# A change to a kernel

A Trainium2 kernel in raw Bass. Each change is traced through the code before it is run; then its result is given, and at the end why.

## The inputs

The reference program's inputs, by name, type and shape:

~~~text
L0_attn_x: float32 [4, 1024, 128]
L0_attn_log_A_real: float32 [128, 64]
L0_attn_A_imag: float32 [128, 64]
L0_attn_C_re: float32 [128, 64]
L0_attn_C_im: float32 [128, 64]
L0_attn_log_dt: float32 [128]
L0_attn_D: float32 [128]
L0_attn_ln_w: float32 [128]
L0_attn_ln_b: float32 [128]
L0_ffn_Wg: float32 [8, 128]
L0_ffn_W1: float32 [8, 341, 128]
L0_ffn_W2: float32 [8, 341, 128]
L0_ffn_W3: float32 [8, 128, 341]
L1_attn_W_query: float32 [128, 128]
L1_attn_W_key: float32 [128, 128]
L1_attn_W_value: float32 [128, 128]
L1_ffn_Wg: float32 [128, 8]
L1_ffn_bg: float32 [8]
L1_ffn_Wt: float32 [128, 1]
L1_ffn_bt: float32 [1]
L1_ffn_W1: float32 [8, 128, 512]
L1_ffn_b1: float32 [8, 512]
L1_ffn_W2: float32 [8, 512, 128]
L1_ffn_b2: float32 [8, 128]
~~~

## The kernel

This version passes the check below. Parts that the changes do not touch are left out, as marked.

~~~python
import math
from contextlib import ExitStack
import numpy as np
import concourse.bass as bass
from concourse import mybir
F32 = mybir.dt.float32
F32R = mybir.dt.float32r
ALU = mybir.AluOpType
ACT = mybir.ActivationFunctionType
AX = mybir.AxisListType
B, L, H = 4, 1024, 128
N = 64
P = 128
G = L // P
W = B * P
E = 8
HID0 = 341
J0 = -(-HID0 // P)
HID1 = 512
J1 = HID1 // P
LN_EPS = 1e-5
THRESHOLD = 0.125
T = G * B
NC = (2 * B * L - E) // W + E
WA, WC = 2 * HID0, 2 * HID0 + J0 * P
assert NC % 2 == 1
GW = 10
UN1 = E * J1
QKV, GATE1 = 2 * E * HID1, 2 * E * HID1 + 3 * P
STAGES = 4
SCALE = float(1.0 / np.sqrt(np.float32(H)))
LO = 32
LAGS = 2 * LO
HH = H // 2
CH = 16
KC = HH // CH
C = 512
CT = C // P
M = C // P
ME = M - 1
MAGIC = 1.5 * 2.0 ** 23
MAGIC_13 = 1.5 * 2.0 ** 10
TWO_PI = 6.283185
# ... lines 44 to 49 left out
    def __init__(self, sem):
        self.sem, self.n = sem, 0
    def mark(self, instruction):
        instruction.then_inc(self.sem, 1)
        self.n += 1
        return self.n
def program(nc, x, state_params, log_dt, skip, ln_w, ln_b, wg0, w0, lag_row,
            dft_fwd, dft_inv, wqkv, wg1, gate_bias, w1_1, b1, w2_1, b2, out):
    ctx = ExitStack()
    with ctx:
        def sb(name, shape, dt=F32):
            return ctx.enter_context(nc.sbuf_tensor(name, shape, dt))
        def sem(name):
            return ctx.enter_context(nc.semaphore(name))
        kernel_dram = nc.dram_tensor("kernel_dram", (H, LO, LO), F32).ap()
        gates_dram = nc.dram_tensor("gates_dram", (T, E, P), F32).ap()
        x_slots = nc.dram_tensor("x_slots", (NC * W, H), F32).ap()
        y_slots = nc.dram_tensor("y_slots", (NC * W, H), F32).ap()
        x_hat_dram = nc.dram_tensor("x_hat_dram", (ME, 4, P, W), F32).ap()
        WCOLS = 2 * E * HID1 + 3 * P + GW + 6
        w_hi = sb("w_hi", [P, WCOLS], F32R)
        w_lo = sb("w_lo", [P, WCOLS], F32R)
        xn = sb("xn", [P, G, W])
        acc = sb("acc", [P, G, W])
        gate2 = sb("gate2", [P, 2, T])
        slot = sb("slot", [P, 2, T], mybir.dt.int32)
# ... lines 76 to 89 left out
        def tmp(name, shape, dt=F32):
            return phase.enter_context(nc.sbuf_tensor(name, shape, dt))
# ... lines 92 to 101 left out
        before = tmp("before", [P, P])
# ... lines 103 to 112 left out
        k_out = tmp("k_out", [LO, 2, 2, CH, LO])
        fwd0 = acc[:].rearrange("p (t r) w -> p t r w", r=2)
        tk = kc[:, 0].rearrange("p a b c -> p (a b c)")
        phase.close()
# ... lines 117 to 131 left out
        xs = tmp("xs", [P, 2, W])
        xn1 = tmp("xn1", [P, 2, W])
        z = tmp("z", [P, M, 2, 2, W])
        fwd = tmp("fwd", [P, CT, 2, C])
        prod = tmp("prod", [P, 8, W])
        vec_rows = tmp("vec_rows", [P, 3, P])
        k_nat = prod[:, 0:2].rearrange("p a b -> p (a b)")
        k_t = xn1[:].rearrange("p a b -> p (a b)").rearrange("p (t h) -> p t h", h=P)
        phase.close()
        phase = ExitStack()
# ... lines 142 to 165 left out
        ps = ctx.enter_context(nc.psum_tensor("ps", [P, 8, W], F32))
# ... lines 167 to 211 left out
        y_stored = [sem(f"y_stored{i}") for i in range(2)]
        rows_back = [sem(f"rows_back{g}") for g in range(G)]
        first_scaled = sem("first_scaled")
        second_scaled = sem("second_scaled")
        x_joined = sem("x_joined")
        second_joined = sem("second_joined")
        norm1_ready = sem("norm1_ready")
        norm2_ready = sem("norm2_ready")
# ... lines 220 to 227 left out
        k_t_copied = sem("k_t_copied")
        khat_mm = sem("khat_mm")
        khat_copied = sem("khat_copied")
        khat_ready = sem("khat_ready")
# ... lines 232 to 237 left out
        products_done = sem("products_done")
        z_ready = sem("z_ready")
        wst1_in = [sem(f"wst1_in{i}") for i in range(STAGES)]
        w1_hi_done = sem("w1_hi_done")
# ... lines 242 to 270 left out
        pt_done = sem("pt_done")
        pt_hi_done = sem("pt_hi_done")
        pt_lo_done = sem("pt_lo_done")
        pv_done = sem("pv_done")
        pv_copied = sem("pv_copied")
        up1_done = sem("up1_done")
        hid1_done = sem("hid1_done")
        hid1_lo_done = sem("hid1_lo_done")
        expert1_done = sem("expert1_done")
        part1_done = sem("part1_done")
        join1_done = sem("join1_done")
        gate1_in0 = sem("gate1_in0")
        gate1_in1 = sem("gate1_in1")
        gate1_in2 = sem("gate1_in2")
        gate1_in3 = sem("gate1_in3")
        final_done = sem("final_done")
        added_done = sem("added_done")
        stored = [sem(f"stored{n}") for n in range(2)]
        gate1_in = [gate1_in0, gate1_in1, gate1_in2, gate1_in3]
        xs_in = [xs_in0, xs_in1]
        block = ctx.enter_context(nc.Block())
        def all_chunks(engine, body):
            body(0, 0, 0)
            with engine.Fori(0, (NC - 3) // 2) as i:
                body(i * 2 + 1, i, 1)
                body(i * 2 + 2, i + 1, 0)
            body(NC - 2, (NC - 2) // 2, 1)
            body(NC - 1, (NC - 1) // 2, 0)
        is_first = lambda q: isinstance(q, int) and q == 0
        is_last = lambda q: isinstance(q, int) and q == NC - 1
        y_parts = ps[:, 4:6].rearrange("p a (t i c) -> p (a t) i c", t=2, i=2)
        k_bank = lambda c: 6 - 2 * (c % 2)
        width0 = lambda j: min(P, HID0 - j * P)
        pieces1 = [(wqkv, lambda a: a.rearrange("p (k e) -> p k e", k=3), QKV, 3 * P), (wg1, lambda a: a, GATE1, GW)]
        for e in range(E):
            pieces1.append((w1_1[e], lambda a: a, e * HID1, HID1))
            pieces1.append((w2_1[e].rearrange("(j f) d -> f j d", j=J1), lambda a: a.rearrange("p (j d) -> p j d", j=J1),
                            E * HID1 + e * HID1, HID1))
        def qkv_piece(m):
            if m < 4:
                return 0, m
            b, i = divmod(m - 4, 6)
            return (b, 4 + i) if i < 2 else (b + 1, i - 2)
        def qkv_after(n):
            m = 4 + 6 * (n // G) + n % G - 1
            return m if 1 <= n % G <= 6 and m < 6 * B else None
        def qkv_dst(m, q, k, v):
            b, i = qkv_piece(m)
            half = slice((i % 2) * C, (i % 2 + 1) * C)
            return q[:, b % 2, half] if i < 2 else k[:, half] if i < 4 else v[:, 4 * (i - 4):4 * (i - 3)]
        def qkv_src(m):
            bank = ps[:, (7, 4, 5, 2)[m] if m < 4 else 7]
            return bank if qkv_piece(m)[1] < 4 else bank.rearrange("p (t e) -> p t e", t=4)
        def turned_dst(pt, n, a):
            return pt[:, n // 2 % 2, 4 * a:4 * a + 4, (n % 2) * P:(n % 2 + 1) * P]
        def turned_src(a):
            return ps[:, 4 + a].rearrange("p (t j) -> p t j", t=4)
        @block.sync
        def _(sp):
            for g in range(G):
                sp.dma_start(xn[:, g, :].rearrange("p (b h) -> p b h", b=B),
# ... lines 332 to 341 left out
            def clear(n):
                a, b_ = blanks[n]
                sp.dma_start(blank[:, a:b_], zeros[:].unsqueeze(1).broadcast_to((P, b_ - a, W))).then_inc(zeros_out, 16)
# ... lines 345 to 357 left out
            def w_load(q, s):
                e = sp.value_load(expert_of[0:1, bass.ds(q, 1)], min_val=0, max_val=E - 1)
                sp.dma_start(wraw[:, s], w0[bass.ds(e, 1)].rearrange("a p w -> p (a w)")).then_inc(wraw_in[s], 16)
            def k_store(c):
                sp.wait_ge(k_copied, 2 * c + 2)
                for half in range(2):
                    heads = half * HH + c * CH
                    sp.dma_start(kernel_dram[heads:heads + CH].rearrange("j m n -> m j n"),
                                 k_out[:, c % 2, half]).then_inc(k_stored[c % 2], 16)
# ... lines 367 to 374 left out
            for c in range(1, KC - 1):
                k_store(c)
            rows_of = lambda a, q: a[bass.ds(q * W, W)].rearrange("(p t) h -> p t h", t=4)
            def x_load(q, s):
                sp.dma_start(xc[:, s], rows_of(x_slots, q)).then_inc(xc_in[s], 16)
# ... lines 380 to 384 left out
            def y_store(q, s):
                sp.wait_ge(y_copied, q + 1)
                sp.dma_start(rows_of(y_slots, q), yo[:, s]).then_inc(y_stored[s], 16)
            def chunk_loads(q, k, s):
                if not (isinstance(q, int) and q + 2 >= NC):
# ... lines 390 to 421 left out
            def gate1_load(g, e):
                src = gates_dram[bass.ds(g * B, B), e, :].partition_broadcast(P)
                sp.dma_start(gate_row1[:, e % 4, :].rearrange("p (b t) -> p b t", b=B), src).then_inc(gate1_in[e % 4], 16)
            for e in range(4):
                gate1_load(0, e)
            def gate1_loads(g, last):
                for e in range(E):
                    sp.wait_ge(part1_done, g * E + e + 1)
                    if e < 4:
                        gate1_load(g, e + 4)
                    elif not last:
                        gate1_load(g + 1, e - 4)
                    if last and e < G - 1:
                        store(e)
            def store(g):
                sp.wait_ge(added_done, g + 1)
                sp.dma_start(out[:, g * P:(g + 1) * P, :].rearrange("b p h -> p b h"),
                             final[:, g % 2].rearrange("p (b h) -> p b h", b=B)).then_inc(stored[g % 2], 16)
# ... lines 440 to 443 left out
            for n in range(2):
                sp.wait_ge(stored[n], 16 * G // 2)
        @block.gpsimd
        def _(pool):
            nc.gpsimd.memset(zeros[:], 0.0).then_inc(zeros_done, 1)
            nc.gpsimd.memset(ident[:], 0.0).then_inc(pool_step, 1)
            nc.gpsimd.memset(before[:], 1.0).then_inc(pool_step, 1)
            nc.gpsimd.memset(ones[:], 1.0).then_inc(pool_step, 1)
            pool.wait_ge(pool_step, 3)
            nc.gpsimd.affine_select(out=ident[:], in_=ident[:], compare_op=ALU.not_equal, fill=1.0, base=0,
                                    pattern=[[-1, P]], channel_multiplier=1).then_inc(ident_done, 1)
            nc.gpsimd.affine_select(out=before[:], in_=before[:], compare_op=ALU.is_gt, fill=0.0, base=0,
                                    pattern=[[1, P]], channel_multiplier=-1).then_inc(ident_done, 1)
            for n, (_, _, col, cols) in enumerate(pieces1):
                pool.wait_ge(w1_hi_done, n + 1)
                nc.gpsimd.tensor_tensor(w_lo[:, col:col + cols], wst1[:, n % STAGES, 0:cols],
                                        w_hi[:, col:col + cols].bitcast(F32), ALU.subtract).then_inc(w1_lo_done, 1)
            of_slots = lambda k, t: bass.IndirectOffsetOnAxis(ap=slot[:, k, t:t + 1], axis=0)
            rows = lambda a, t: a[:, t // B, (t % B) * P:(t % B + 1) * P]
            pool.wait_ge(zeros_out, 16 * -(-NC // 2))
            pool.wait_ge(slots_done, 3)
            for t in range(T):
                for k in range(2):
                    nc.gpsimd.indirect_dma_start(x_slots, of_slots(k, t), rows(xn, t), None).then_inc(scattered, 16)
            def hidden_low(q, j):
                pool.wait_ge(hid_done, q * J0 + j + 1)
                f = width0(j)
                nc.gpsimd.tensor_tensor(hid_lo[0:f, j], hid[0:f, j], hid_hi[0:f, j].bitcast(F32),
                                        ALU.subtract).then_inc(hid_lo_done, 1)
            def up_low(q, s):
                pool.wait_ge(up_hi_done, q + 1)
                nc.gpsimd.tensor_tensor(wc[:, s, 1, 0:WA], wraw[:, s, 0:WA], wc[:, s, 0, 0:WA].bitcast(F32),
                                        ALU.subtract).then_inc(up_lo_done, 1)
            def chunk_low(q, k, s):
                hidden_low(q, 0)
                if not is_last(q):
                    up_low(q + 1, 1 - s)
                hidden_low(q, 1)
                hidden_low(q, 2)
            up_low(0, 0)
            all_chunks(pool, chunk_low)
            for n in range(2):
                pool.wait_ge(y_stored[n], 16 * (1 + (NC + 1 - n) // 2))
            for t in range(T):
                nc.gpsimd.indirect_dma_start(rows(acc, t), None, y_slots, of_slots(0, t)).then_inc(rows_back[t // B], 16)
            pool.wait_ge(rows_in, 48)
            row = lambda i: vec_rows[:, i].unsqueeze(1).broadcast_to((P, B, P))
            for_batch = lambda a: a.rearrange("p (b h) -> p b h", b=B)
            for g in range(G):
                pool.wait_ge(xs_in[g % 2], 16 * (g // 2 + 1))
                nc.gpsimd.tensor_tensor(for_batch(xs[:, g % 2]), for_batch(xs[:, g % 2]), row(2), ALU.add).then_inc(xb_done, 1)
                pool.wait_ge(first_scaled, g + 1)
                pool.wait_ge(xb_done, g + 1)
                nc.gpsimd.tensor_tensor(acc[:, g], acc[:, g], xs[:, g % 2], ALU.add).then_inc(x_joined, 1)
            def second_outputs(g):
                for t in range(g * B, (g + 1) * B):
                    nc.gpsimd.indirect_dma_start(rows(prod, t), None, y_slots, of_slots(1, t)).then_inc(rows_back[g], 16)
            def join_second(g):
                pool.wait_ge(second_scaled, g + 1)
                pool.wait_ge(x_joined, g + 1)
                nc.gpsimd.tensor_tensor(acc[:, g], acc[:, g], prod[:, g], ALU.add).then_inc(second_joined, 1)
            pool.wait_ge(z_ready, M)
            for g in range(2):
                second_outputs(g)
            join_second(0)
            for g in range(G):
                pool.wait_ge(norm1_done, g + 1)
                nc.gpsimd.tensor_tensor(for_batch(xn[:, g]), for_batch(xn[:, g]), row(1), ALU.mult).then_inc(scaled_done, 1)
                if g + 1 < G:
                    join_second(g + 1)
                if g + 2 < G:
                    second_outputs(g + 2)
            for n in range(B * G):
                pool.wait_ge(inverse_done, n + 1)
                nc.gpsimd.tensor_tensor(prob[:, n % 2, C:], prob[:, n % 2, C:], sm[:, n % 2, 3:4].broadcast_to((P, L - C)),
                                        ALU.mult).then_inc(prob_done[1], 1)
        @block.scalar
        def _(act_e):
            copy = lambda dst, src: nc.scalar.activation(dst, src, ACT.Copy)
            w_next = [0]
            def weights(count):
                for n in range(w_next[0], min(w_next[0] + count, len(pieces1))):
                    _, _, col, cols = pieces1[n]
                    act_e.wait_ge(wst1_in[n % STAGES], 16 * (n // STAGES + 1))
                    copy(w_hi[:, col:col + cols], wst1[:, n % STAGES, 0:cols]).then_inc(w1_hi_done, 1)
                    w_next[0] = n + 1
            def root0(half):
                t = slice(half * T // 2, (half + 1) * T // 2)
                act_e.wait_ge(stats_done, half + 1)
                nc.scalar.activation(rstd[:, t], mv[:, t, 1], ACT.Sqrt, bias=eps[:]).then_inc(root_done, 1)
            root0(0)
            for g in range(G):
                act_e.wait_ge(xt_done, g + 1)
                copy(xt[:, g % 2], ps[:, g % 2]).then_inc(xt_copied, 1)
                if g == 1:
                    root0(1)
                weights(1 if g < 2 else 2)
            act_e.wait_ge(decay_done, 1)
            nc.scalar.activation(ks[:, 5], ks[:, 4], ACT.Tanh, scale=0.5).then_inc(trig_done, 1)
            nc.scalar.activation(ks[:, 6], ks[:, 4], ACT.Exp).then_inc(trig_done, 1)
            act_e.wait_ge(top2_done, 1)
            nc.scalar.activation(p2, m2, ACT.Exp).then_inc(top2_exp_done, 1)
            act_e.wait_ge(phase_done, 1)
# ... lines 547 to 549 left out
            def k_copy(c):
                for half in range(2):
                    act_e.wait_ge(k_mm_done, 2 * c + half + 1)
                    if c >= 2 and half == 0:
                        act_e.wait_ge(k_stored[c % 2], 32 * (c // 2))
                    copy(k_out[:, c % 2, half], ps[0:LO, k_bank(c) + half].rearrange("p (a b) -> p a b", a=CH)).then_inc(k_copied, 1)
            def spectra_copy(m):
                for k in range(4):
                    n = 4 * m + k
                    act_e.wait_ge(spectra_mm, n + 1)
                    if m:
                        act_e.wait_ge(spectra_stored[k], 16 * m)
                    copy(wst1[:, k], ps[:, k]).then_inc(spectra_copied, 1)
                    act_e.wait_ge(spectra_copied, n + 1)
                    act_e.dma_start(x_hat_dram[m, k], wst1[:, k]).then_inc(spectra_stored[k], 16)
# ... lines 565 to 581 left out
            def up_high(q, k, s):
                act_e.wait_ge(wraw_in[s], (k + 1) * 16)
                copy(wc[:, s, 0, 0:WA], wraw[:, s, 0:WA]).then_inc(up_hi_done, 1)
            def down_high(q, s):
                if not (isinstance(q, int) and q < 2):
                    act_e.wait_ge(chunk_done, q - 1)
                copy(wc[:, s, 0, WA:WC], wraw[:, s, WA:WC]).then_inc(down_hi_done, 1)
            def input_high(q, s):
                act_e.wait_ge(xct_done, q + 1)
                copy(xct_hi[:, s], ps[:, 6]).then_inc(xct_hi_done, 1)
            def output_half(q, k, s):
                act_e.wait_ge(chunk_done, q + 1)
                act_e.wait_ge(y_stored[s], (k + 1) * 16)
                copy(yo[:, s], y_parts[:, :, 1]).then_inc(y_half_copied, 1)
            def chunk_act(q, k, s):
                for j in range(J0):
# ... lines 598 to 602 left out
                    if is_last(q):
                        continue
                    if j == 0:
                        up_high(q + 1, k + s, 1 - s)
                    elif j == 1:
                        input_high(q + 1, 1 - s)
                    else:
                        down_high(q + 1, 1 - s)
            act_e.wait_ge(tables_done, 2 * KC)
            act_e.wait_ge(w1_lo_done, len(pieces1))
            up_high(0, 0, 0)
            down_high(0, 0)
            k_copy(KC - 1)
            input_high(0, 0)
            all_chunks(act_e, chunk_act)
            output_half(NC - 1, (NC - 1) // 2, 0)
            act_e.wait_ge(k_t_done, 1)
            for a in range(2):
                copy(k_t[:, 4 * a:4 * a + 4], ps[:, a].rearrange("p (t h) -> p t h", t=4)).then_inc(k_t_copied, 1)
            for m in range(M):
                act_e.wait_ge(khat_mm, m + 1)
                copy(khat[:, m].rearrange("p (c r) h -> p r c h", c=2),
                     ps[:, 4 + m].rearrange("p (r c h) -> p r c h", r=2, c=2)).then_inc(khat_copied, 1)
            def times_gates(y, k, g):
                for b in range(B):
                    c = slice(b * P, (b + 1) * P)
                    last = nc.scalar.activation(y[:, g, c], y[:, g, c], ACT.Copy, scale=gate2[:, k, g * B + b:g * B + b + 1])
                return last
            def second_times_gates(g):
                act_e.wait_ge(rows_back[g], 2 * 16 * B)
                times_gates(prod, 1, g).then_inc(second_scaled, 1)
            def root(i, g, signal, stats_ready):
                act_e.wait_ge(stats_ready, g + 1)
                nc.scalar.activation(mid[:, g % 2, i, 0], mid_mv[:, g % 2, i, :, 1], ACT.Sqrt, bias=eps[:]).then_inc(signal, 1)
            def normalised(dst, src, i, g, ready, signal):
                act_e.wait_ge(ready, g + 1)
                for b in range(B):
                    c = slice(b * P, (b + 1) * P)
                    last = nc.scalar.activation(dst[:, c], src[:, c], ACT.Identity, bias=mid[:, g % 2, i, 2, b:b + 1],
                                                scale=mid[:, g % 2, i, 0, b:b + 1])
                last.then_inc(signal, 1)
            def high_part(g):
                act_e.wait_ge(xt1_done, g + 1)
                copy(xt1_hi[:, g], ps[:, 4 + g % 2]).then_inc(xt1_hi_done, 1)
            for g in range(G):
                act_e.wait_ge(rows_back[g], 16 * B)
                times_gates(acc, 0, g).then_inc(first_scaled, 1)
            for i in range(G + 2):
                if i < G:
                    root(0, i, root1_done, mid_stats)
                if 1 <= i <= G:
                    root(1, i - 1, root2_done, mid_stats2)
                if i >= 2:
                    high_part(i - 2)
                if i < G:
                    normalised(xn[:, i], ps[:, i % 4], 0, i, norm1_ready, norm1_done)
                if 1 <= i <= G:
                    normalised(xn1[:, (i - 1) % 2], xn[:, i - 1], 1, i - 1, norm2_ready, xn1_done)
                if i == 0:
                    second_times_gates(0)
                if i + 1 < G:
                    second_times_gates(i + 1)
            def qkv_high(m):
                act_e.wait_ge(qkv_mm, m + 1)
                copy(qkv_dst(m, q_hi, k_hi, v_hi), qkv_src(m)).then_inc(qkv_hi_done, 1)
            def turned_high(n):
                for a in range(2):
                    act_e.wait_ge(pt_done, 2 * n + a + 1)
                    copy(turned_dst(pt_hi, n, a), turned_src(a)).then_inc(pt_hi_done, 1)
            def softmax_exp(n):
                act_e.wait_ge(max_done, n + 1)
                nc.scalar.activation(prob[:, n % 2], ps[:, 2 * (n % 2):2 * (n % 2) + 2].rearrange("p a w -> p (a w)"), ACT.Exp,
                                     bias=sm[:, n % 2, 1:2], scale=SCALE, accum_out=sm[:, n % 2, 2:3]).then_inc(exp1_done, 1)
            def attended(k):
                act_e.wait_ge(pv_done, k + 1)
                b, t = divmod(2 * k, G)
                copy(acc[:, t:t + 2, b * P:(b + 1) * P], ps[:, 6, 0:2 * P].rearrange("p (t j) -> p t j", t=2)).then_inc(pv_copied, 1)
            for m in range(4):
                qkv_high(m)
            softmax_exp(0)
            softmax_exp(1)
            for n in range(B * G):
                if n == 1:
                    act_e.wait_ge(gate_soft, 1)
                    nc.scalar.activation(gl[:, :, 0:E], gl[:, :, 0:E], ACT.Exp).then_inc(gate_exp_done, 1)
                    nc.scalar.activation(gl[:, :, E:E + 1], gl[:, :, E:E + 1], ACT.Tanh, scale=0.5).then_inc(gate_exp_done, 1)
                turned_high(n)
                if n == 4:
                    act_e.wait_ge(gates1_turned, 1)
                    copy(gates_t, ps[:, 7, 0:2 * P].rearrange("p (a t) -> p a t", a=2)).then_inc(gates1_copied, 1)
                if n % 2 == 0 and n >= 4:
                    attended(n // 2 - 2)
                if qkv_after(n) is not None:
                    qkv_high(qkv_after(n))
                if n + 2 < B * G:
# ... lines 698 to 700 left out
            def hidden1(g):
                for u in range(UN1):
                    act_e.wait_ge(up1_done, g * UN1 + u + 1)
                    nc.scalar.activation(hid1[:, u % 4], ps[:, u % 4], ACT.Gelu_apprx_tanh, bias=b1_sb[:, u:u + 1])
                    nc.scalar.activation(hid1_hi[:, u % 4], ps[:, u % 4], ACT.Gelu_apprx_tanh,
                                         bias=b1_sb[:, u:u + 1]).then_inc(hid1_done, 1)
# ... lines 707 to 709 left out
        def _(dve):
            step = Tally(dve_step)
            need = lambda v: dve.wait_ge(dve_step, v)
            tt, ts, stt = nc.vector.tensor_tensor, nc.vector.tensor_scalar, nc.vector.scalar_tensor_tensor
            mul, add, sub = ALU.mult, ALU.add, ALU.subtract
            K = lambda i: ks[:, i]
            a_im, c_re, c_im = small[:, 1], small[:, 2], small[:, 3]
            step.mark(nc.vector.memset(eps[:], LN_EPS))
            def inverse_root(r, var, t):
                v = step.mark(nc.vector.reciprocal(r, r))
                need(v)
                v = step.mark(tt(t, r, r, mul))
                need(v)
                v = step.mark(stt(t, var, LN_EPS, t, add, mul))
                need(v)
                v = step.mark(ts(t, t, -0.5, 1.5, mul, add))
                need(v)
                v = step.mark(tt(r, r, t, mul))
                need(v)
            def moments0(g, signal=False):
                dve.wait_ge(x_in[g], 16)
                for b in range(B):
                    st = (g % 2) * B + b
                    v = step.mark(nc.vector.bn_stats(stats[:, st], xn[:, g, b * P:(b + 1) * P]))
                need(v)
                for b in range(B):
                    last = nc.vector.bn_aggr(mv[:, g * B + b], stats[:, (g % 2) * B + b])
                if signal:
                    last.then_inc(stats_done, 1)
                else:
                    step.mark(last)
            def normalise0(half):
                t = slice(half * T // 2, (half + 1) * T // 2)
                dve.wait_ge(root_done, half + 1)
                inverse_root(rstd[:, t], mv[:, t, 1], newton[:, t])
                for g in range(half * G // 2, (half + 1) * G // 2):
                    for b in range(B):
                        t = g * B + b
                        v = nc.vector.tensor_scalar(xn[:, g, b * P:(b + 1) * P], xn[:, g, b * P:(b + 1) * P],
                                                    mv[:, t, 0:1], rstd[:, t:t + 1], sub, mul)
                    v.then_inc(xn_ready, 1)
# ... lines 751 to 758 left out
            v = step.mark(nc.vector.tensor_copy(ks[:, 2], small[:, 0]))
            pair = lambda i: ks[:, i:i + 2]
            X, NN, R, PP = pair(1), pair(5), pair(7), pair(9)
            need(v)
            v = step.mark(ts(X, X, 88.0, -87.0, ALU.min, ALU.max))
            need(v)
            v = step.mark(ts(NN, X, 1.0 / math.log(2.0), None, mul))
            need(v)
            v = step.mark(ts(NN, NN, MAGIC, MAGIC, add, sub))
# ... lines 768 to 771 left out
            need(v)
            v = step.mark(ts(PP, R, 1.0 / math.factorial(7), None, mul))
            for k in range(6, 0, -1):
                need(v)
# ... lines 776 to 781 left out
            s_th = step.mark(tt(K(9), K(1), a_im, mul))
            step.mark(ts(K(3), K(2), -1.0, None, mul))
            nc.vector.scalar_tensor_tensor(K(4), K(2), -1.0, K(1), mul, mul).then_inc(decay_done, 1)
            need(s_th)
            v = step.mark(nc.vector.tensor_copy(th_hi[:], K(9)))
            need(v)
            step.mark(tt(K(10), K(9), th_hi[:].bitcast(F32), sub))
            v = step.mark(ts(K(11), th_hi[:].bitcast(F32), INV_2PI_HI, None, mul))
            need(v)
            v = step.mark(ts(K(12), K(11), MAGIC, MAGIC, add, sub))
            need(v)
            step.mark(tt(K(11), K(11), K(12), sub))
            v = step.mark(ts(K(13), K(10), INV_2PI_HI, None, mul))
            need(v)
            v = step.mark(stt(K(13), K(9), INV_2PI_LO, K(13), mul, add))
# ... lines 797 to 806 left out
            nc.vector.tensor_tensor(K(12), K(14), K(12), sub).then_inc(phase_done, 1)
            wide = lambda a: a.unsqueeze(2).broadcast_to((P, T, E))
            revb = rev.unsqueeze(1).broadcast_to((P, T, E))
            dve.wait_ge(logits_done, G)
# ... lines 811 to 828 left out
            dve.wait_ge(top2_exp_done, 1)
            v = step.mark(ts(p1, p2, 1.0, None, add))
            need(v)
            v = step.mark(nc.vector.reciprocal(p1, p1))
# ... lines 833 to 850 left out
            R_ = lambda i: route[:, i]
# ... lines 852 to 864 left out
            need(v)
            v = step.mark(ts(R_(5), R_(5), float(W), None, mul))
            need(v)
            v = step.mark(tt(rank, rank, R_(5).unsqueeze(1).broadcast_to((P, T, E)), add))
# ... lines 869 to 881 left out
            need(v)
            ts(expert_of[:], expert_f[:], float(E - 1), None, ALU.min).then_inc(slots_done, 1)
            step.mark(tt(K(17), K(3), K(3), mul))
            v = step.mark(tt(K(18), a_im, a_im, mul))
# ... lines 886 to 889 left out
            need(v)
            v = step.mark(ts(K(17), K(17), 2.0 / C, None, mul))
            dve.wait_ge(trig_done, 4)
            step.mark(tt(K(8), K(8), K(8), mul))
# ... lines 894 to 918 left out
            need(v)
            v = step.mark(ts(K(21), K(19), -1.0, None, mul))
            FH, FL, AR, CTR, CTI, NCTR = K(15), K(16), K(4), K(19), K(22), K(21)
            lag = lagv.unsqueeze(1).broadcast_to((P, CH, LAGS))
            lo, hi = slice(0, LO), slice(LO, LAGS)
            def angles(c):
                k = lambda i: kc[:, c % 2, i]
                col = lambda a: a[:, c * CH:(c + 1) * CH].unsqueeze(2).broadcast_to((P, CH, LAGS))
                v1 = step.mark(tt(k(0), col(FH), lag, mul))
                v2 = step.mark(tt(k(2), col(FL), lag, mul))
# ... lines 929 to 939 left out
            def powers(c):
                k = lambda i: kc[:, c % 2, i]
                g_ = lambda i: kg[:, c % 2, i]
                col = lambda a: a[:, c * CH:(c + 1) * CH].unsqueeze(2).broadcast_to((P, CH, LO))
                dve.wait_ge(sin_done, 3 * c + 3)
                v1 = step.mark(ts(k(1), k(5), -2.0, 1.0, mul, add))
# ... lines 946 to 964 left out
            def input_low(q, s):
                dve.wait_ge(xct_hi_done, q + 1)
                tt(xct_lo[:, s], ps[:, 6], xct_hi[:, s].bitcast(F32), sub).then_inc(xct_lo_done, 1)
            def down_low(q, s):
                dve.wait_ge(down_hi_done, q + 1)
                tt(wc[:, s, 1, WA:WC], wraw[:, s, WA:WC], wc[:, s, 0, WA:WC].bitcast(F32), sub).then_inc(down_lo_done, 1)
            def output(q, s):
                dve.wait_ge(y_half_copied, q + 1)
                tt(yo[:, s], yo[:, s], y_parts[:, :, 0], add).then_inc(y_copied, 1)
# ... lines 974 to 992 left out
            for n in range(2):
                dve.wait_ge(y_stored[n], 16 * (1 + (NC + 1 - n) // 2))
            wide3 = lambda a: a.rearrange("p (b h) -> p b h", b=B)
            T_ = lambda i: prod[:, i]
            dve.wait_ge(rows_in, 48)
            v = step.mark(ts(vec_rows[:, 0], vec_rows[:, 0], 1.0, 1.0 / C, add, mul))
            need(v)
            for m in range(M):
                X = (lambda c, ri: ps[:, 4 + 2 * c + ri]) if m == ME else (lambda c, ri: z[:, m, c, ri])
                Z = lambda c, ri: z[:, m, c, ri]
                K_ = lambda kind: khat[:, m, kind].unsqueeze(1).broadcast_to((P, B, P))
                o_re, o_im = (sub, add) if m < M // 2 else (add, sub)
                dve.wait_ge(khat_copied, m + 1)
                v = step.mark(tt(khat[:, m, 0], khat[:, m, 0], vec_rows[:, 0], add))
# ... lines 1007 to 1009 left out
                dve.wait_ge(khat_ready, 2 * m + 2)
                dve.wait_ge(x_hat_done, 1) if m == ME else dve.wait_ge(spectra_in[m], 16)
                dve.wait_ge(z_ready, m) if m else dve.wait_ge(k_t_done, 1)
                for n, (ri, kind) in enumerate(((0, 0), (1, 1), (0, 1), (1, 0), (0, 2), (1, 3), (0, 3), (1, 2))):
                    v = step.mark(tt(wide3(T_(n)), wide3(X(0, ri)), K_(kind), mul))
# ... lines 1015 to 1027 left out
                tt(Z(1, 0), T_(4), T_(0), add)
                tt(Z(1, 1), T_(6), T_(2), add).then_inc(z_ready, 1)
            def moments(src, i, g, signal):
                for b in range(B):
                    v = step.mark(nc.vector.bn_stats(stats[:, i * B + b], src[:, b * P:(b + 1) * P]))
                need(v)
                for b in range(B):
                    last = nc.vector.bn_aggr(mid_mv[:, g % 2, i, b], stats[:, i * B + b])
                last.then_inc(signal, 1)
            def norm_factors(i, g, root_done_, signal):
                m, mv_ = mid[:, g % 2, i], mid_mv[:, g % 2, i]
                dve.wait_ge(root_done_, g + 1)
                inverse_root(m[:, 0], mv_[:, :, 1], m[:, 1])
                stt(m[:, 2], mv_[:, :, 0], -1.0, m[:, 0], mul, mul).then_inc(signal, 1)
            def residual(g):
                dve.wait_ge(y_done, g + 1)
                moments(ps[:, g % 4], 0, g, mid_stats)
            def layer0_sum(g):
                dve.wait_ge(second_joined, g + 1)
                dve.wait_ge(scaled_done, g + 1)
                tt(xn[:, g], xn[:, g], acc[:, g], add).then_inc(x1_done, 1)
                dve.wait_ge(x1_done, g + 1)
                moments(xn[:, g], 1, g, mid_stats2)
            def low1(g):
                dve.wait_ge(xt1_hi_done, g + 1)
                tt(xt1_lo[:, g], ps[:, 4 + g % 2], xt1_hi[:, g].bitcast(F32), sub).then_inc(xt1_lo_done, 1)
# ... lines 1054 to 1064 left out
            def qkv_low(m):
                dve.wait_ge(qkv_hi_done, m + 1)
                tt(qkv_dst(m, q_lo, k_lo, v_lo), qkv_src(m), qkv_dst(m, q_hi, k_hi, v_hi).bitcast(F32), sub).then_inc(qkv_lo_done, 1)
            def row_max(n):
                s = n % 2
                dve.wait_ge(s_done, n + 1)
                v = step.mark(nc.vector.reduce_max(sm[:, s, 0:1], ps[:, 2 * s:2 * s + 2].rearrange("p a w -> p (a w)"), AX.X))
                need(v)
                ts(sm[:, s, 1:2], sm[:, s, 0:1], -SCALE, None, mul).then_inc(max_done, 1)
            def inverse_sum(n):
                s = n % 2
                dve.wait_ge(exp1_done, n + 1)
                nc.vector.reciprocal(sm[:, s, 3:4], sm[:, s, 2:3]).then_inc(inverse_done, 1)
                dve.wait_ge(inverse_done, n + 1)
                ts(prob[:, s, 0:C], prob[:, s, 0:C], sm[:, s, 3:4], None, mul).then_inc(prob_done[0], 1)
            def turned_low(n):
                for a in range(2):
                    dve.wait_ge(pt_hi_done, 2 * n + a + 1)
                    tt(turned_dst(pt_lo, n, a), turned_src(a), turned_dst(pt_hi, n, a).bitcast(F32), sub).then_inc(pt_lo_done, 1)
            gw, thr = gl[:, :, 0:E], gl[:, :, E:E + 1]
            per_token = lambda i: gs[:, i].unsqueeze(2).broadcast_to((P, T, E))
            def gate_logits():
                dve.wait_ge(biases_in, 48)
                dve.wait_ge(logits1_done, G)
                v = step.mark(tt(gl[:], ps[:, 6, 0:T * GW].rearrange("p (t e) -> p t e", e=GW),
                                 bias1[:].unsqueeze(1).broadcast_to((P, T, GW)), add))
                need(v)
                v = step.mark(nc.vector.reduce_max(gs[:, 0], gw, AX.X))
                need(v)
                tt(gw, gw, per_token(0), sub).then_inc(gate_soft, 1)
            def gate_weights():
# ... lines 1096 to 1104 left out
                need(v)
                v = step.mark(ts(gw, gw, 0.0, None, ALU.max))
                need(v)
                v = step.mark(nc.vector.reduce_sum(gs[:, 0], gw, AX.X))
                need(v)
                v = step.mark(ts(gs[:, 1], gs[:, 0], 0.0, None, ALU.is_equal))
                need(v)
                v = step.mark(tt(gs[:, 0], gs[:, 0], gs[:, 1], add))
# ... lines 1113 to 1122 left out
            for n in range(B * G):
# ... lines 1124 to 1129 left out
                turned_low(n)
                if qkv_after(n) is not None:
                    qkv_low(qkv_after(n))
            def weigh1(g, e):
                dve.wait_ge(gate1_in[e % 4], 16 * (2 * g + e // 4 + 1))
                dve.wait_ge(expert1_done, g * E + e + 1)
                stt(part1[:, e % 2], ps[:, 4 + e % 2], b2_sb[:, e:e + 1], gate_row1[:, e % 4], add, mul).then_inc(part1_done, 1)
            def join1(g, e):
                a = acc[:, bass.ds(g, 1), :].rearrange("p a w -> p (a w)")
                dve.wait_ge(part1_done, g * E + e + 1)
                if e:
                    dve.wait_ge(join1_done, g * E + e)
                tt(a, a, part1[:, e % 2], add).then_inc(join1_done, 1)
            def add_final(g):
                if g >= 2:
                    dve.wait_ge(stored[g % 2], 16 * (g // 2))
                dve.wait_ge(final_done, g + 1)
                tt(final[:, g % 2], ps[:, 6 + g % 2], xn[:, g], add).then_inc(added_done, 1)
            def hidden1(g, first=False, last=False):
                for u in range(UN1):
# ... lines 1150 to 1152 left out
                    if not (first and e == 0):
                        to, ex = (g, e - 1) if e else (g - 1, E - 1)
                        if j == 2:
                            weigh1(to, ex)
# ... lines 1157 to 1169 left out
        def _(pe):
            mm = nc.tensor.matmul
            def three(dst, a_hi, a_lo, b_hi, b_lo, first=True, last=True):
                mm(dst, a_lo, b_hi, start=first, stop=False)
                mm(dst, a_hi, b_lo, start=False, stop=False)
                return mm(dst, a_hi, b_hi, start=False, stop=last)
            pe.wait_ge(ident_done, 1)
            pe.wait_ge(small_in, 80)
            def logits(g):
                pe.wait_ge(xt_copied, g + 1)
                for b in range(B):
                    o = ps[:, 2, (g * B + b) * E:(g * B + b + 1) * E]
                    last = mm(o, xt[:, g % 2, b * P:(b + 1) * P], wg0_sb[:], start=True, stop=True)
                last.then_inc(logits_done, 1)
# ... lines 1184 to 1196 left out
            def spectra(m):
                for k in range(4):
                    c, part_ = divmod(k, 2)
                    if m:
                        pe.wait_ge(spectra_copied, 4 * (m - 1) + k + 1)
                    elif k == 3:
                        pe.wait_ge(slots_done, 1)
                    for t in range(CT):
                        last = mm(ps[:, k], fwd0[:, t, part_, m * P:(m + 1) * P], xn[:, c * CT + t],
                                  start=(t == 0), stop=(t == CT - 1))
                    last.then_inc(spectra_mm, 1)
# ... lines 1208 to 1221 left out
            def turn_inputs(q, k, s):
                pe.wait_ge(xc_in[s], (k + 1) * 16)
                for t in range(4):
                    last = nc.tensor.transpose(ps[:, 6, t * P:(t + 1) * P], xc[:, s, t], ident[:])
                last.then_inc(xct_done, 1)
            def up(s, j):
                f, r = width0(j), (s + j) % 2
                for bank, col in ((r, 0), (2 + r, HID0)):
                    w = slice(col + j * P, col + j * P + f)
                    last = three(ps[0:f, bank], wc[:, s, 0, w], wc[:, s, 1, w], xct_hi[:, s], xct_lo[:, s])
                last.then_inc(up_done, 1)
            def down(q, s, j):
                f = width0(j)
                pe.wait_ge(hid_lo_done, q * J0 + j + 1)
                if j == 0:
                    pe.wait_ge(down_lo_done, q + 1)
                    if is_first(q):
                        pe.wait_ge(k_copied, 2 * KC)
                    else:
                        pe.wait_ge(y_copied, q)
                w = wc[0:f, s, :, WA + j * P:WA + (j + 1) * P]
# ... lines 1243 to 1277 left out
            for m in range(M):
                for part_ in range(2):
                    for t in range(CT):
                        last = mm(ps[:, 4 + m, part_ * 2 * P:(part_ + 1) * 2 * P], fwd[:, t, part_, m * P:(m + 1) * P],
                                  halves[:, t], start=(t == 0), stop=(t == CT - 1))
                last.then_inc(khat_mm, 1)
            pe.wait_ge(khat_copied, M)
            for k in range(4):
# ... lines 1286 to 1290 left out
            def logits1(g):
                pe.wait_ge(xt1_lo_done, g + 1)
                for b in range(B):
                    c = slice(b * P, (b + 1) * P)
                    o = ps[:, 6, (g * B + b) * GW:(g * B + b + 1) * GW]
                    w = slice(GATE1, GATE1 + GW)
                    last = three(o, xt1_hi[:, g, c], xt1_lo[:, g, c], w_hi[:, w], w_lo[:, w])
                last.then_inc(logits1_done, 1)
            def turn1(g):
                pe.wait_ge(xn1_done, g + 1)
                for b in range(B):
                    last = nc.tensor.transpose(ps[:, 4 + g % 2, b * P:(b + 1) * P], xn1[:, g % 2, b * P:(b + 1) * P], ident[:])
                last.then_inc(xt1_done, 1)
            def positions(g, tiles=range(M)):
                c, t = divmod(g, CT)
                if g >= 4:
                    pe.wait_ge(norm1_done, g - 3)
                for m in tiles:
                    for part_ in range(2):
                        last = mm(ps[:, g % 4], inv[:, m, part_, t * P:(t + 1) * P], z[:, m, c, part_],
                                  start=(m == 0 and part_ == 0), stop=(m == M - 1 and part_ == 1))
                if M - 1 in tiles:
                    last.then_inc(y_done, 1)
            pe.wait_ge(inv_in, 16)
            for m in range(M):
                pe.wait_ge(z_ready, m + 1)
                for g in range(4):
                    positions(g, range(m, m + 1))
# ... lines 1319 to 1325 left out
            def qkv(m):
# ... lines 1327 to 1331 left out
                if i < 4:
                    w = slice(QKV + (i // 2) * P, QKV + (i // 2 + 1) * P)
                    gr = slice(4 * (i % 2), 4 * (i % 2) + 4)
                    last = three(src.rearrange("p (t j) -> p t j", t=4), w_hi[:, w], w_lo[:, w],
                                 xt1_hi[:, gr, cols], xt1_lo[:, gr, cols])
                else:
                    w = slice(QKV + 2 * P, QKV + 3 * P)
                    for t in range(4):
# ... lines 1340 to 1342 left out
            def scores(n):
                b, jt = divmod(n, G)
                pe.wait_ge(qkv_lo_done, 4 + 6 * b if jt >= 4 or b == 0 else 3 + 6 * b)
                if n >= 2:
                    pe.wait_ge(exp1_done, n - 1)
                j = slice(jt * P, (jt + 1) * P)
                for a in range(2):
                    i = slice(a * C, (a + 1) * C)
                    last = three(ps[:, 2 * (n % 2) + a], k_hi[:, j], k_lo[:, j], q_hi[:, b % 2, i], q_lo[:, b % 2, i])
                last.then_inc(s_done, 1)
            def turn_probabilities(n):
                for a in range(2):
                    pe.wait_ge(prob_done[a], n + 1)
                    if n >= 1:
                        pe.wait_ge(pt_lo_done, 2 * n - 1 + a)
                    for t in range(4):
                        last = nc.tensor.transpose(ps[:, 4 + a, t * P:(t + 1) * P],
                                                   prob[:, n % 2, (4 * a + t) * P:(4 * a + t + 1) * P], ident[:])
                    last.then_inc(pt_done, 1)
            def attend(k, half):
                pe.wait_ge(pt_lo_done, 4 * k + 4)
                pe.wait_ge(qkv_lo_done, 4 + 6 * (2 * k // G) + 1 + half)
                if k and half == 0:
                    pe.wait_ge(pv_copied, k)
                for t in range(4 * half, 4 * half + 4):
                    last = three(ps[:, 6, 0:2 * P], v_hi[:, t], v_lo[:, t], pt_hi[:, k % 2, t], pt_lo[:, k % 2, t],
                                 first=(t == 0), last=(t == G - 1))
                if half:
                    last.then_inc(pv_done, 1)
# ... lines 1372 to 1396 left out
            def up1(g, u):
                xh, xl = (t[:, bass.ds(g, 1), :].rearrange("p a w -> p (a w)") for t in (xt1_hi, xt1_lo))
                w = slice(u * P, (u + 1) * P)
                three(ps[:, u % 4], w_hi[:, w], w_lo[:, w], xh, xl).then_inc(up1_done, 1)
            def down1(g, u):
                e, j = divmod(u, J1)
                pe.wait_ge(hid1_lo_done, g * UN1 + u + 1)
                w = slice(E * HID1 + u * P, E * HID1 + (u + 1) * P)
                last = three(ps[:, 4 + e % 2], w_hi[:, w], w_lo[:, w], hid1_hi[:, u % 4], hid1_lo[:, u % 4],
                             first=(j == 0), last=(j == J1 - 1))
                if j == J1 - 1:
                    last.then_inc(expert1_done, 1)
            def turn_out(g):
                if g >= 2:
                    pe.wait_ge(added_done, g - 1)
                for b in range(B):
                    last = nc.tensor.transpose(ps[:, 6 + g % 2, b * P:(b + 1) * P], acc[:, g, b * P:(b + 1) * P], ident[:])
                last.then_inc(final_done, 1)
            def experts1(g, last):
                for u in range(UN1):
                    if u + 3 < UN1 or not last:
                        up1(g + (u + 3) // UN1, (u + 3) % UN1)
                    down1(g, u)
                    if last and u % J1 == 0 and u // J1 >= 1:
                        pe.wait_ge(join1_done, (u // J1) * E)
                        turn_out(u // J1 - 1)
# ... lines 1423 to 1432 left out
def kernel(**inputs):
    from concourse import bacc
    from concourse.bass_utils import run_bass_kernel_spmd
    nc = bacc.Bacc("TRN2", target_bir_lowering=False, num_devices=1)
    arrays = layout({k: np.asarray(v) for k, v in inputs.items()})
    aps = {n: nc.dram_tensor(n, a.shape, F32, kind="ExternalInput").ap() for n, a in arrays.items()}
    out = nc.dram_tensor("out", (B, L, H), F32, kind="ExternalOutput").ap()
    program(nc, out=out, **aps)
    return run_bass_kernel_spmd(nc, [arrays], core_ids=[0]).results[0]["out"]
def layout(a):
    def by_state(p):
        return p.reshape(2, HH, N).transpose(0, 2, 1).reshape(P, HH)
# ... lines 1445 to 1470 left out
~~~

## The check

Each version is built for the chip and then run in the instruction-level simulator with its race detector on. The run must end, and the outputs must be finite and agree with the reference within bounds. A version can fail by a data race, a semaphore race, a deadlock, NaN or inf, wrong values, a read of memory that it has not written, or a refusal by the build. The simulator fills memory that was never written with NaN and refuses most reads of bytes that still belong to an earlier tile.

## Change 1, to the kernel above

~~~diff
--- before.py
+++ after.py
@@ -298,6 +298,7 @@
             body(NC - 1, (NC - 1) // 2, 0)
         is_first = lambda q: isinstance(q, int) and q == 0
         is_last = lambda q: isinstance(q, int) and q == NC - 1
+        second_part = lambda g: xn1 if g < 2 else prod
         y_parts = ps[:, 4:6].rearrange("p a (t i c) -> p (a t) i c", t=2, i=2)
         k_bank = lambda c: 6 - 2 * (c % 2)
         width0 = lambda j: min(P, HID0 - j * P)
@@ -489,23 +490,27 @@
             pool.wait_ge(rows_in, 48)
             row = lambda i: vec_rows[:, i].unsqueeze(1).broadcast_to((P, B, P))
             for_batch = lambda a: a.rearrange("p (b h) -> p b h", b=B)
-            for g in range(G):
+            def join_x(g):
                 pool.wait_ge(xs_in[g % 2], 16 * (g // 2 + 1))
                 nc.gpsimd.tensor_tensor(for_batch(xs[:, g % 2]), for_batch(xs[:, g % 2]), row(2), ALU.add).then_inc(xb_done, 1)
                 pool.wait_ge(first_scaled, g + 1)
                 pool.wait_ge(xb_done, g + 1)
                 nc.gpsimd.tensor_tensor(acc[:, g], acc[:, g], xs[:, g % 2], ALU.add).then_inc(x_joined, 1)
             def second_outputs(g):
+                pool.wait_ge(first_scaled, g + 1)
                 for t in range(g * B, (g + 1) * B):
-                    nc.gpsimd.indirect_dma_start(rows(prod, t), None, y_slots, of_slots(1, t)).then_inc(rows_back[g], 16)
+                    nc.gpsimd.indirect_dma_start(rows(second_part(g), t), None, y_slots, of_slots(1, t)).then_inc(rows_back[g], 16)
             def join_second(g):
                 pool.wait_ge(second_scaled, g + 1)
                 pool.wait_ge(x_joined, g + 1)
-                nc.gpsimd.tensor_tensor(acc[:, g], acc[:, g], prod[:, g], ALU.add).then_inc(second_joined, 1)
-            pool.wait_ge(z_ready, M)
+                nc.gpsimd.tensor_tensor(acc[:, g], acc[:, g], second_part(g)[:, g], ALU.add).then_inc(second_joined, 1)
+            pool.wait_ge(khat_mm, M)
             for g in range(2):
                 second_outputs(g)
+            for g in range(4):
+                join_x(g)
             join_second(0)
+            pool.wait_ge(z_ready, M)
             for g in range(G):
                 pool.wait_ge(norm1_done, g + 1)
                 nc.gpsimd.tensor_tensor(for_batch(xn[:, g]), for_batch(xn[:, g]), row(1), ALU.mult).then_inc(scaled_done, 1)
@@ -513,6 +518,8 @@
                     join_second(g + 1)
                 if g + 2 < G:
                     second_outputs(g + 2)
+                if g + 4 < G:
+                    join_x(g + 4)
             for n in range(B * G):
                 pool.wait_ge(inverse_done, n + 1)
                 nc.gpsimd.tensor_tensor(prob[:, n % 2, C:], prob[:, n % 2, C:], sm[:, n % 2, 3:4].broadcast_to((P, L - C)),
@@ -630,7 +637,7 @@
                 return last
             def second_times_gates(g):
                 act_e.wait_ge(rows_back[g], 2 * 16 * B)
-                times_gates(prod, 1, g).then_inc(second_scaled, 1)
+                times_gates(second_part(g), 1, g).then_inc(second_scaled, 1)
             def root(i, g, signal, stats_ready):
                 act_e.wait_ge(stats_ready, g + 1)
                 nc.scalar.activation(mid[:, g % 2, i, 0], mid_mv[:, g % 2, i, :, 1], ACT.Sqrt, bias=eps[:]).then_inc(signal, 1)
@@ -647,6 +654,8 @@
             for g in range(G):
                 act_e.wait_ge(rows_back[g], 16 * B)
                 times_gates(acc, 0, g).then_inc(first_scaled, 1)
+            for g in range(2):
+                second_times_gates(g)
             for i in range(G + 2):
                 if i < G:
                     root(0, i, root1_done, mid_stats)
@@ -658,9 +667,7 @@
                     normalised(xn[:, i], ps[:, i % 4], 0, i, norm1_ready, norm1_done)
                 if 1 <= i <= G:
                     normalised(xn1[:, (i - 1) % 2], xn[:, i - 1], 1, i - 1, norm2_ready, xn1_done)
-                if i == 0:
-                    second_times_gates(0)
-                if i + 1 < G:
+                if 2 <= i + 1 < G:
                     second_times_gates(i + 1)
             def qkv_high(m):
                 act_e.wait_ge(qkv_mm, m + 1)
~~~

### Trace

**Step 1. The hunks, in order.**
- Hunk 1: new name `second_part(g)`, giving `xn1` ([P, 2, W]) for g = 0, 1 and `prod` ([P, 8, W]) for g = 2..7.
- Hunk 2 (GpSimd): the x-join loop becomes `join_x(g)`. `second_outputs(g)` gains a wait on `first_scaled` and gathers into `second_part(g)`. `join_second` reads `second_part(g)`. The first two gathers follow `khat_mm` >= M instead of `z_ready` >= M. Then come `join_x(0..3)`, `join_second(0)` and the `z_ready` wait.
- Hunk 3 (GpSimd): `join_x(g + 4)` closes iteration g, for g = 0..3.
- Hunk 4 (ScalarE): the gate multiply runs on `second_part(g)`.
- Hunk 5 (ScalarE): `second_times_gates(0)` and `(1)` run before the root loop.
- Hunk 6 (ScalarE): inside the loop the call is made only for 2 <= i + 1 < G.

**Step 2. Shapes and indices of `second_part`.** `rows(a, t)` is `a[:, t // B, (t % B) * P:...]`. For g = 0, t = 0..3 gives index 0; for g = 1, t = 4..7 gives index 1. Both lie inside `xn1`. For g = 7, t = 28..31 gives `prod` index 7, the last. `times_gates(y, k, g)` uses `y[:, g, c]` and `join_second` uses `[:, g]`, the same indices. Everything is F32 in SBUF, legal for GpSimd and ScalarE. `xn1` is allocated before the lambda is ever called. No tensor is added, so no space sum is needed.

**Step 3. Does the early gather overwrite live bytes of `xn1`?** `k_t = xn1[:]...` covers all 1024 columns. ScalarE writes it with `copy(k_t[:, 4 * a:4 * a + 4], ps[:, a]...)`, signalling `k_t_copied`. The printed matmuls read `halves[:, t]`; the definition of `halves` is left out, and a view of `k_t` is the case that matters. Each m ends with `last.then_inc(khat_mm, 1)`, M = 4 in all. The Trainium skill's TensorE page says matmuls start and complete in program order, so `khat_mm` = 4 means every transform matmul has finished reading. The gathers follow `pool.wait_ge(khat_mm, M)`. The ScalarE writes of `k_t` precede those reads, provided the left-out PE lines wait on `k_t_copied`, which is untouched. The later x_hat matmuls have their body left out. On the printed lines the overwrite is ordered.

**Step 4. `prod` is released by which wait now?** `T_(n)` is `prod[:, n]`, used by VectorE until `z_ready` = 4. The first gather into `prod` is `second_outputs(2)`, in GpSimd iteration 0, after `pool.wait_ge(z_ready, M)`. Gathers 0 and 1, issued before that wait, touch only `xn1`. `k_nat` in `prod[:, 0:2]` is older still.

**Step 5. Can `rows_back[g]` be met by the wrong increments?** The first gather gives 4 × 16 = 64, the second another 64, on one semaphore. ScalarE waits `rows_back[g], 16 * B` (64), scales, and signals `first_scaled`. If the second gather were in flight before that wait was passed, a mix could make 64. Formerly the whole x-join loop had waited `first_scaled` up to 8. That order is gone, but `pool.wait_ge(first_scaled, g + 1)` now stands inside `second_outputs(g)`: 1 for g = 0, 2 for g = 1, 8 for g = 7. The second 64 cannot start before the first wait is passed. The replacement wait does the job of the removed order.

**Step 6. Does ScalarE overwrite `xn1` before its new reader is done?** `normalised(xn1[:, 0], ...)` at i = 1 waits `norm2_ready` >= 1. That comes from `norm_factors`, which follows the statistics of `layer0_sum(0)`, which waited `second_joined` >= 1, the increment on the add that read `xn1[:, 0]`. At i = 2, slot 1 needs `norm2_ready` >= 2, hence `second_joined` >= 2. At i = 3, slot 0 no longer holds gathered rows. The caller of `norm_factors` is left out, but `root2_done` comes from `root(1, g)`, waiting `mid_stats2`, which itself follows `layer0_sum`; the chain holds.

**Step 7. Progress at the start.** GpSimd waits `khat_mm` 4: PE needs `k_t_copied`, which ScalarE produces before the gate loops. ScalarE copies khat for m = 0..3, then scales `acc` for all eight g, needing only gathers already issued. Then `second_times_gates(0)` needs `rows_back[0]` = 128. GpSimd issues that gather after `first_scaled` 1, with no wait on later ScalarE work; g = 1 is alike with `first_scaled` 2. `join_second(0)` needs `second_scaled` 1 and `x_joined` 1. Neither needs `z_ready`. No circle.

**Step 8. Progress in the loops.** GpSimd iteration 0: `norm1_done` 1, scale, `join_second(1)` (`second_scaled` 2 already, `x_joined` 2 of 4 made), `second_outputs(2)`, `join_x(4)`. ScalarE i = 1 needs `mid_stats2` 1, fed by `second_joined` 1 and `scaled_done` 1, both available; then `second_times_gates(2)` waits gather 2. GpSimd iteration 1: `norm1_done` 2 is signalled in i = 1 before that wait; `join_second(2)` takes `second_scaled` 3. Middle, iteration 3: `join_second(4)` needs `x_joined` 5, made by `join_x(4)` in iteration 0; `join_x(7)` ends it. ScalarE i = 6 handles g = 7, whose gather came in iteration 5. Iteration 6 does `join_second(7)`; iteration 7 adds nothing. ScalarE covers g = 0, 1, then 2..7, each once, in the order `second_scaled` counts.

**Step 9. Do the `xs` loads still flow?** Joins 0..3 precede the `z_ready` wait; 4..7 now wait for `norm1_done` 1..4. Two slots exist, so a reload of slot g % 2 must follow join g - 2; loads 6 and 7 then depend on joins 4 and 5. If the same queue issued `inv` or spectra loads behind load 6, `norm1_done` 1 could not come. Those load lines are left out, so this stays open and cannot support a fault. The printed counts `16 * (g // 2 + 1)` still match join order.

**Step 10. Same-engine order.** `join_x(g)` waits `xb_done` g + 1 before reading `xs`. `join_second` waits `x_joined` g + 1 before reading `acc[:, g]`. The GpSimd page's rule about waiting on a producer's semaphore is met. `acc[:, 0]` is changed before `z_ready`, while the printed products use only `prod`, `z`, `khat` and PSUM. `xn[:, g]` is still scaled only after `norm1_done`.

**Step 11. Weighing.** No printed line gives a fault. The riskiest new access is the gather into `xn1` over `k_t`, closed by `pool.wait_ge(khat_mm, M)`; its later reuse is closed by `dve.wait_ge(second_joined, g + 1)`. The remaining doubt is the unseen order of the `xs` loads, which would show as a deadlock. The forecast is a pass.

Verdict before the run: it passes the check (chance of passing: 82 in 100).

### Result

The version passed the check.

## Why change 1 passed

A near version failed with a semaphore race:

~~~text
SemaphoreRace: Pool (I-841) increments semaphore 157:rows_back0 from 64 to 80 and is not ordered after Activation (I-1379)'s wait for it >= 64, which can be met by Pool (I-743) (incremented it to 16), Pool (I-746) (incremented it to 32), Pool (I-749) (incremented it to 48), Pool (I-752) (incremented it to 64) and also by Pool (I-746) (incremented it to 32), Pool (I-749) (incremented it to 48), Pool (I-752) (incremented it to 64) and this update: on hardware the wait may pass after either.
~~~

From that version to this one:

~~~diff
--- before.py
+++ after.py
@@ -498,4 +498,5 @@
                 nc.gpsimd.tensor_tensor(acc[:, g], acc[:, g], xs[:, g % 2], ALU.add).then_inc(x_joined, 1)
             def second_outputs(g):
+                pool.wait_ge(first_scaled, g + 1)
                 for t in range(g * B, (g + 1) * B):
                     nc.gpsimd.indirect_dma_start(rows(second_part(g), t), None, y_slots, of_slots(1, t)).then_inc(rows_back[g], 16)
~~~

The easiest place to break is `rows_back[g]`, because two gather sets count on it. The first set adds 4 × 16 = 64, and `act_e.wait_ge(rows_back[g], 16 * B)` waits for that before scaling `acc`. The second set adds another 64 and is awaited by `2 * 16 * B` = 128.

Before the change, every second gather came after a GpSimd loop that had waited for `first_scaled` up to 8, and after `z_ready`. The change moves gathers 0 and 1 ahead of the joins; without the added `first_scaled` wait, the nearest wait before them is the one on `khat_mm`. That count says nothing about whether ScalarE has passed its wait for 64.

The near version lacks `pool.wait_ge(first_scaled, g + 1)`. Its message shows Pool I-841 taking `rows_back0` from 64 to 80, not ordered after Activation I-1379's wait for 64. With the line, ScalarE must pass that wait and scale group g before any second gather of g is issued.

The rule behind the message: increments beyond those a wait counts must be ordered after the wait, or after the increments that it counts. The DMA page gives the chip reason: in-flight DMAs sharing a semaphore can fill each other's counts.

The new use of `xn1` is held by `pool.wait_ge(khat_mm, M)` before the gathers (the definition of `halves` is left out) and by `second_joined` upstream of `norm2_ready` before ScalarE rewrites the slots. `prod` is gathered into only after `z_ready` reaches M.

The trace in hindsight. The forecast was right. Step 5 decided it: it asked whether 64 could be made of mixed increments and closed that with the same line whose absence the near version's message shows. Its counts of 64, 64 and 128 recount correctly, as do the iterations in step 8. Step 3 rested partly on the left-out definition of `halves`, and steps 3 and 7 on the unseen PE wait for `k_t_copied`; step 6 rested on the unseen call of `norm_factors`. Step 9's doubt about the order of the `xs` loads is settled for the simulator: the run ended, so no deadlock arose there.

To carry over. When gathers move earlier and two sets count on one semaphore, check that a wait still holds the second set until the consumer has passed its wait for the first set's count, or until all the first set's increments have been made. Here that order used to come from a loop that the change moved.
